# A change to a kernel

A Trainium2 kernel in raw Bass. Each change is traced through the code before it is run; then its result is given, and at the end why.

## The inputs

The reference program's inputs, by name, type and shape:

~~~text
x: float32 [2, 2048, 512]
cond_2048: float32 [2, 1024]
mask_BxSx1_fk1: float32 [2, 2048, 1]
L0_cond_ln_w: float32 [512]
L0_cond_ln_b: float32 [512]
L0_cond_Wq: float32 [512, 512]
L0_cond_bq: float32 [512]
L0_cond_Wk: float32 [512, 512]
L0_cond_bk: float32 [512]
L0_cond_Wv: float32 [512, 512]
L0_cond_bv: float32 [512]
L0_cond_W_emb: float32 [1024, 1024]
L0_cond_b_emb: float32 [1024]
L0_cond_ln2_w: float32 [512]
L0_cond_ln2_b: float32 [512]
L0_cond_W_out: float32 [512, 512]
L0_cond_b_out: float32 [512]
~~~

## The kernel

This version passes the check below. Parts that the changes do not touch are left out, as marked.

~~~python
from contextlib import ExitStack
import concourse.bass as bass
from concourse import mybir
F32 = mybir.dt.float32
F32R = mybir.dt.float32r
U32 = mybir.dt.uint32
I32 = mybir.dt.int32
ALU = mybir.AluOpType
ACT = mybir.ActivationFunctionType
AX_X = mybir.AxisListType.X
P = 128
EPS = 1e-5
MASK_PENALTY = 1e6
RSQRT_SEED = 0x5F3759DF
LEAST = 3.0e38
STAT_STEPS = 20
def cond_linear_attention(nc, x, cond, mask, ln_w, ln_b, wq, bq, wk, bk, wv, bv, w_emb, b_emb,
                          ln2_w, ln2_b, w_out, b_out, out):
    B, S, D = x.shape
    TE = cond.shape[1]
    DH = 64
    NB = D // P
    C = 4 * P
    NT = C // P
    NC = S // C
    NTE = TE // P
    H = D // DH
    YW = P + 2
    YS = 2 * P
    assert NT == 4 and NB == 4 and H == 8 and B == 2 and NC == 4 and NTE == 8
    x_tok = x.rearrange("b (n p) d -> p (b n) d", p=P)
    out_tok = out.rearrange("b (n p) d -> p (b n) d", p=P)
    mask_row = mask.rearrange("b s o -> o (b s)")
    LNW, LNB, BK, LN2W, LN2B, BEMB = 0, NB, 2 * NB, 3 * NB, 4 * NB, 5 * NB
    COND = BEMB + 2 * NB
    ROWS = COND + B * NTE
    with ExitStack() as ctx:
        def sb(name, shape, dt=F32):
            return ctx.enter_context(nc.sbuf_tensor(name, shape, dt))
        def sem(name):
            return ctx.enter_context(nc.semaphore(name))
        ps = ctx.enter_context(nc.psum_tensor("ps", [P, 8, 512], F32))
        A, BB = 0, 4
        wk_hi, wk_lo = sb("wk_hi", [P, NB, D], F32R), sb("wk_lo", [P, NB, D], F32R)
        wq_hi, wq_lo = sb("wq_hi", [P, NB, D], F32R), sb("wq_lo", [P, NB, D], F32R)
        wo_hi, wo_lo = sb("wo_hi", [P, NB, D], F32R), sb("wo_lo", [P, NB, D], F32R)
        wv_sc = sb("wv_sc", [P, NB, D])
        bq_all, bv_all, bo_all = (sb(n, [P, D]) for n in ("bq_all", "bv_all", "bo_all"))
        ident = sb("ident", [P, P])
        ones = sb("ones", [P, P])
        vec_rows = sb("vec_rows", [ROWS, P])
        cols = sb("cols", [P, ROWS])
        semb = sb("semb", [P, NTE, B])
        semb_t = sb("semb_t", [P, B * NTE])
        emb_cols = sb("emb_cols", [P, B, 2 * NB])
        ab = sb("ab", [P, B, 2, NB])
        x_in = sb("x_in", [P, NT, D])
# ... lines 58 to 68 left out
        eq = sb("eq", [P, NC * NT, D])
        g_acc = sb("g_acc", [P, NB, D])
        att = sb("att", [P, NB, YW])
# ... lines 72 to 78 left out
                    "b": sb(n + "_b", [P, NT]), "r": sb(n + "_r", [P, NT]),
                    "shift": sb(n + "_shift", [P, NT])}
        xst, yst = stat_tiles("xst"), [stat_tiles("yst0"), stat_tiles("yst1")]
        go = sb("go", [P, 1])
        res = sb("res", [P, NT, D])
        rec = sb("rec", [P, 2, H])
        eqT, gT = z[:], res[:]
        y = [ekTm[:], x_in[:], ekTm[:], ekTm[:]]
        hT = [(ek_hi[:], ek_lo[:]), (z_hi[:], z_lo[:])]
        u = [kT[:, 0, :], kT[:, 1, :], qs[:, 0, :], qs[:, 1, :]]
        th = [ekT[:, 0, :], ekT[:, 1, :], pen_bias[:, 0, :], pen_bias[:, 1, :]]
        wemb = [kT[:, 0, :], kT[:, 1, :], ekT[:, 0, :], ekT[:, 1, :], pen_bias[:, 0, :], pen_bias[:, 1, :]] + \
            [x_in[:, t, :] for t in range(NT)]
        NW = len(wemb)
        emb_rows = g_acc[0:B, 0:2, :].rearrange("b k d -> b (k d)")
        wk_raw, wq_raw, wv_raw, wo_raw = g_acc[:], ekTm[:], wv_sc[:], res[:]
        bk_rows = qs[:, 0, :]
        lnb_wide = qs[:, 1, :].rearrange("p (c d) -> p c d", c=NB)
        names = """vec_in wk_in wq_in wv_in wo_in bias_in ident0 ident_ok ones_ok vec_ps cols_ok
            lnb_ok bias_ps bk_row_ok bk_ps bk_ok bq_ok wk_hi_ok wq_hi_ok wv_ok wo_hi_ok wk_lo_ok wq_lo_ok wo_lo_ok
            sig_ok semb_step semb_ok emb_ps emb_ok embT_ps embc_ok ab_step att0
            x_ok mask_ok pen_ok penb_ok xstat x_norm z_ok zT_ps zT_hi_ok zT_lo_ok z_hi_ok z_lo_ok
            k_ps k_max k_nmax k_exp k_masked k_shift k_saved k_alpha zs_step
            ek_ps ek_hi_ok ek_lo_ok g_ps g_ok q_ps q_sum q_max q_shift q_exp reset_ok
            rz_ok gT_ps gT_ok att_ps att_step
# ... lines 104 to 108 left out
        wemb_in = [sem(f"wemb_in{n}") for n in range(2 * NTE)]
        def blk(t, n):
            return t[:, n * P:(n + 1) * P]
        block = ctx.enter_context(nc.Block())
        @block.sync
        def _(sp):
            def load_x(i):
                sp.dma_start(x_in[:], x_tok[:, bass.ts(i, NT), :]).then_inc(s["x_ok"], 16)
            def load_mask(i):
                sp.dma_start(mrow[:], mask_row[0:1, bass.ts(i, C)].broadcast_to([P, C])).then_inc(s["mask_ok"], 16)
            def load_res(g, t):
                sp.dma_start(res[:, t, :], x_tok[:, NT * g + t, :]).then_inc(res_in[t], 16)
            def load_wemb(first, end):
                for n in range(first, end):
                    h, t = n // NTE, n % NTE
                    sp.dma_start(wemb[n % NW], w_emb[t * P:(t + 1) * P, h * D:(h + 1) * D]).then_inc(wemb_in[n], 16)
            def next_chunk(i):
                sp.wait_ge(s["z_ok"], NT * i + NT)
                load_x(i + 1)
                sp.wait_ge(s["k_masked"], NB * i + NB)
                load_mask(i + 1)
            for v, at in ((ln_w, LNW), (ln_b, LNB), (bk, BK), (ln2_w, LN2W), (ln2_b, LN2B), (b_emb, BEMB)):
                n = v.shape[0] // P
                sp.dma_start(vec_rows[at:at + n, :], v.rearrange("(c p) -> c p", p=P)).then_inc(s["vec_in"], 16)
            sp.dma_start(vec_rows[COND:ROWS, :], cond.rearrange("b (t p) -> (b t) p", p=P)).then_inc(s["vec_in"], 16)
            load_mask(0)
            for v, to in ((bq, bq_all), (bv, bv_all), (b_out, bo_all)):
                sp.dma_start(to[:], v.rearrange("(o d) -> o d", o=1).broadcast_to([P, D])).then_inc(s["bias_in"], 16)
            sp.dma_start(wo_raw, w_out.rearrange("(c p) n -> p c n", p=P)).then_inc(s["wo_in"], 16)
            for b in range(B):
                i0 = b * NC
                with sp.Fori(0, NC - 1) as c:
                    next_chunk(i0 + c)
                if b == 0:
                    sp.wait_ge(s["k_masked"], NB * NC)
                    sp.wait_ge(s["z_ok"], NT * NC)
                    load_mask(NC)
                    load_wemb(0, NW)
                    sp.wait_ge(s["emb_ps"], 1)
                    load_wemb(NW, 2 * NTE)
                sp.wait_ge(s["att_ps"], b + 1)
                for t in range(NT):
                    load_res(i0, t)
                for g in range(i0, i0 + NC):
                    for t in range(NT):
                        sp.wait_ge(s["o_ok"], NT * g + t + 1)
                        sp.dma_start(out_tok[:, NT * g + t, :], res[:, t, :]).then_inc(stored[t], 16)
                        if g + 1 < i0 + NC:
                            if t:
                                sp.wait_ge(stored[t - 1], 16 * g + 16)
                                load_res(g + 1, t - 1)
                    if g + 1 < i0 + NC:
                        sp.wait_ge(stored[NT - 1], 16 * g + 16)
                        load_res(g + 1, NT - 1)
                    if g == i0 and b + 1 < B:
                        sp.wait_ge(s["ynT_ps"], NB * (g + 2))
                        load_x(i0 + NC)
            for t in range(NT):
                sp.wait_ge(stored[t], 16 * B * NC)
        @block.scalar
        def _(act):
            def copy(o, i, done, scale=1.0):
                act.activation(o, i, ACT.Copy, scale=scale).then_inc(s[done], 1)
            def ln_weight(f):
                return cols[:, LNW + f:LNW + f + 1]
            act.dma_start(x_in[:], x_tok[:, 0:NT, :]).then_inc(s["x_ok"], 16)
            for w, raw, done in ((wk, wk_raw, "wk_in"), (wq, wq_raw, "wq_in"), (wv, wv_raw, "wv_in")):
                act.dma_start(raw, w.rearrange("(c p) n -> p c n", p=P)).then_inc(s[done], 16)
            def normalise_x(i, z_read=False):
                act.wait_ge(s["x_norm"], i + 1)
                for t in range(NT):
                    if z_read:
                        act.wait_ge(s["z_lo_ok"], NT * (i - 1) + t + 1)
                    act.activation(z[:, t, :], x_in[:, t, :], ACT.Identity, bias=xst["shift"][:, t:t + 1],
                                   scale=xst["r"][:, t:t + 1]).then_inc(s["z_ok"], 1)
            def zT_high(i, bank):
                for f in range(NB):
                    act.wait_ge(s["zT_ps"], NB * i + f + 1)
                    copy(zT_hi[:, f, :], ps[:, bank + f, :], "zT_hi_ok")
            def z_high(i):
                for t in range(NT):
                    act.wait_ge(s["z_ok"], NT * i + t + 1)
                    copy(z_hi[:, t, :], z[:, t, :], "z_hi_ok")
            def k_phase(i):
                def pen_with_bias(j):
                    if j < 2:
                        act.wait_ge(s["pen_ok"], i + 1)
                    else:
                        act.wait_ge(s["k_max"], NB * i + j - 1)
                    act.activation(pen_bias[:, j % 2, :], pen[:], ACT.Identity,
                                   bias=cols[:, BK + j:BK + j + 1]).then_inc(s["penb_ok"], 1)
                def exp_k(j):
                    act.wait_ge(s["k_nmax"], NB * i + j + 1)
                    if j >= 2:
                        act.wait_ge(s["k_masked"], NB * i + j - 1)
                    act.activation(ekT[:, j % 2, :], kT[:, j % 2, :], ACT.Exp, bias=nmax[:, j:j + 1],
                                   accum_out=zs_new[:, 0, j:j + 1]).then_inc(s["k_exp"], 1)
                pen_with_bias(0)
                pen_with_bias(1)
                exp_k(0)
                pen_with_bias(2)
                exp_k(1)
                pen_with_bias(3)
                exp_k(2)
                exp_k(3)
            def exp_q(i, c, t):
                act.wait_ge(s["q_shift"], NT * i + t + 1)
                to = eq[:, c * NT + t, :] if isinstance(c, int) else \
                    eq[:, bass.ds(c * NT + t, 1), :].rearrange("p o d -> p (o d)")
                act.activation(to, qs[:, t % 2, :], ACT.Exp).then_inc(s["q_exp"], 1)
            def ek_high(i):
                for t in range(NT):
                    act.wait_ge(s["ek_ps"], NT * i + t + 1)
                    copy(ek_hi[:, t, :], ps[:, A + t, :], "ek_hi_ok")
            def phase1(i, c, first, last):
                if first:
                    z_high(i)
                    k_phase(i)
                else:
                    k_phase(i)
                    act.wait_ge(s["g_ps"], NB * i)
                    z_high(i)
                act.wait_ge(s["k_shift"], i + 1)
                act.activation(alpha[:], dmax[:], ACT.Exp).then_inc(s["k_alpha"], 1)
                exp_q(i, c, 0)
                if not last:
                    act.wait_ge(s["z_hi_ok"], NT * i + NT)
                    normalise_x(i + 1, z_read=True)
                exp_q(i, c, 1)
                if not last:
                    exp_q(i, c, 2)
                    exp_q(i, c, 3)
                    zT_high(i + 1, BB)
                ek_high(i)
            def turn_q(g):
                for j in range(NB):
                    act.wait_ge(s["eqT_ps"], NB * g + j + 1)
                    copy(eqT[:, j, :], ps[:, BB + j, :], "eqT_ok")
            def normalise_y(g):
                act.wait_ge(s["y_norm"], g + 1)
                for t in range(NT):
                    y_t = y[g % NC][:, t, :]
                    act.activation(y_t, y_t, ACT.Identity, bias=yst[g % 2]["shift"][:, t:t + 1],
                                   scale=yst[g % 2]["r"][:, t:t + 1]).then_inc(s["yn_ok"], 1)
            def scale_shift(b, g):
                act.wait_ge(s["ab_step"], 3 * B)
                for f in range(NB):
                    act.wait_ge(s["ynT_ps"], NB * g + f + 1)
                    act.activation(u[f], ps[:, BB + f, :], ACT.Identity, bias=ab[:, b, 1, f:f + 1],
                                   scale=ab[:, b, 0, f:f + 1]).then_inc(s["u_ok"], 1)
                for f in range(NB):
                    act.wait_ge(s["u_ok"], NB * g + f + 1)
                    if g:
                        act.wait_ge(s["h_lo_ok"], NB * (g - 1) + f + 1)
                    act.activation(th[f], u[f], ACT.Tanh, scale=0.5).then_inc(s["th_ok"], 1)
            def h_high(g):
                for f in range(NB):
                    act.wait_ge(s["h_ok"], NB * g + f + 1)
                    copy(hT[g % 2][0][:, f, :], th[f], "h_hi_ok")
            act.wait_ge(s["cols_ok"], 1)
            act.wait_ge(s["wk_in"], 16)
            for f in range(NB):
                copy(wk_hi[:, f, :], wk_raw[:, f, :], "wk_hi_ok", ln_weight(f))
            normalise_x(0)
            act.wait_ge(s["wq_in"], 16)
            for f in range(NB):
                copy(wq_hi[:, f, :], wq_raw[:, f, :], "wq_hi_ok", ln_weight(f))
            zT_high(0, BB)
            act.wait_ge(s["bk_ok"], 1)
            for b in range(B):
                i0 = b * NC
                phase1(i0, 0, True, False)
                if b == 0:
                    act.activation(semb_t[:], cols[:, COND:ROWS], ACT.Tanh, scale=0.5).then_inc(s["sig_ok"], 1)
                    act.wait_ge(s["wo_in"], 16)
                    for f in range(NB):
                        copy(wo_hi[:, f, :], wo_raw[:, f, :], "wo_hi_ok", 0.5)
# ... lines 286 to 288 left out
                with act.Fori(1, NC - 1) as c:
                    phase1(i0 + c, c, False, False)
                phase1(i0 + NC - 1, NC - 1, False, True)
                act.wait_ge(s["z_hi_ok"], NT * (i0 + NC))
                act.wait_ge(s["z_lo_ok"], NT * (i0 + NC))
                turn_q(i0)
                exp_q(i0 + NC - 1, NC - 1, 2)
                act.wait_ge(s["wo_lo_ok"], NB)
                if b:
                    for t in range(NT):
                        act.wait_ge(stored[t], 16 * i0)
                for f in range(NB):
                    act.wait_ge(s["gT_ps"], NB * b + f + 1)
                    copy(gT[:, f, :], ps[:, BB + f, :], "gT_ok")
                exp_q(i0 + NC - 1, NC - 1, 3)
                act.wait_ge(s["y_ps"], NT * (i0 + 1))
                turn_q(i0 + 1)
                normalise_y(i0)
                act.wait_ge(s["y_ps"], NT * (i0 + 2))
                turn_q(i0 + 2)
                scale_shift(b, i0)
                act.wait_ge(s["y_ps"], NT * (i0 + 3))
                turn_q(i0 + 3)
                normalise_y(i0 + 1)
                h_high(i0)
                for g in range(i0 + 1, i0 + NC):
                    scale_shift(b, g)
                    if g + 1 < i0 + NC:
                        normalise_y(g + 1)
                    elif b + 1 < B:
                        act.wait_ge(s["y_ps"], NT * (i0 + NC))
                        normalise_x(i0 + NC)
                    h_high(g)
# ... lines 322 to 325 left out
        def _(pool):
            pool.memset(ident[:], 0.0).then_inc(s["ident0"], 1)
            pool.wait_ge(s["ident0"], 1)
            pool.affine_select(out=ident[:], in_=ident[:], compare_op=ALU.not_equal, fill=1.0, base=0,
                               pattern=[[-1, P]], channel_multiplier=1).then_inc(s["ident_ok"], 1)
            pool.wait_ge(s["bias_in"], 48)
            for b in range(B):
                with pool.Fori(b * NC, b * NC + NC) as i:
                    for t in range(NT):
                        pool.wait_ge(s["z_hi_ok"], NT * i + t + 1)
                        pool.tensor_tensor(z_lo[:, t, :], z[:, t, :], z_hi[:, t, :].bitcast(F32),
                                           ALU.subtract).then_inc(s["z_lo_ok"], 1)
# ... lines 338 to 348 left out
        def _(dve):
            def carry():
                dve.memset(go[:], 0.0)
            def tile_stats(src, st, t, step):
                dve.bn_stats(st["raw"][:, t, :], src[:, t, :]).then_inc(s[step], 1)
            def finish_stats(st, step, base, done, between=lambda k: None):
                n = NT
                def link(ins):
                    nonlocal n
                    n += 1
                    ins.then_inc(s[step], 1)
                def here():
                    between(n - 2 * NT)
                    dve.wait_ge(s[step], base + n)
# ... lines 363 to 385 left out
            def x_stats(i):
                dve.wait_ge(s["x_ok"], 16 * i + 16)
                for t in range(NT):
                    tile_stats(x_in, xst, t, "xstat")
                finish_stats(xst, "xstat", STAT_STEPS * i, "x_norm")
            def penalty(i):
                dve.wait_ge(s["mask_ok"], 16 * i + 16)
                if not isinstance(i, int) or i:
                    dve.wait_ge(s["penb_ok"], NB * i)
                dve.tensor_scalar(pen[:], mrow[:], 1.0, MASK_PENALTY, ALU.subtract, ALU.mult).then_inc(s["pen_ok"], 1)
            def zT_low(i, bank):
                for f in range(NB):
                    dve.wait_ge(s["zT_hi_ok"], NB * i + f + 1)
                    dve.tensor_tensor(zT_lo[:, f, :], ps[:, bank + f, :], zT_hi[:, f, :].bitcast(F32),
                                      ALU.subtract).then_inc(s["zT_lo_ok"], 1)
            def k_phase(i):
                def masked(j):
                    dve.wait_ge(s["k_exp"], NB * i + j + 1)
                    dve.scalar_tensor_tensor(out=ekTm[:, j, :], in0=ekT[:, j % 2, :], scalar=1.0, in1=mrow[:],
                                             op0=ALU.mult, op1=ALU.mult,
                                             accum_out=zs_new[:, 1, j:j + 1]).then_inc(s["k_masked"], 1)
                for j in range(NB):
                    n = NB * i + j + 1
                    dve.wait_ge(s["penb_ok"], n)
                    if j >= 2:
                        dve.wait_ge(s["k_exp"], NB * i + j - 1)
                    dve.wait_ge(s["k_ps"], n)
                    carry()
                    dve.tensor_tensor_reduce(kT[:, j % 2, :], ps[:, BB + j, :], pen_bias[:, j % 2, :], 1.0,
                                             kmax[:, j:j + 1], ALU.add, ALU.max,
                                             kmax_new[:, j:j + 1]).then_inc(s["k_max"], 1)
                    if j:
                        masked(j - 1)
                    dve.wait_ge(s["k_max"], n)
                    dve.tensor_scalar(nmax[:, j:j + 1], kmax_new[:, j:j + 1], -1.0, None, ALU.mult).then_inc(s["k_nmax"], 1)
                masked(NB - 1)
            def g_phase(i):
                for j in range(NB):
                    dve.wait_ge(s["k_alpha"], i + 1)
                    dve.wait_ge(s["g_ps"], NB * i + j + 1)
                    dve.scalar_tensor_tensor(out=g_acc[:, j, :], in0=g_acc[:, j, :], scalar=alpha[:, j:j + 1],
                                             in1=ps[:, A + j, :], op0=ALU.mult, op1=ALU.add).then_inc(s["g_ok"], 1)
            def q_tile(i, t, bank):
                n = NT * i + t + 1
                dve.wait_ge(s["q_ps"], n)
                if t >= 2:
                    dve.wait_ge(s["q_exp"], NT * i + t - 1)
                dve.tensor_tensor(qs[:, t % 2, :], ps[:, bank, :], bq_all[:], ALU.add).then_inc(s["q_sum"], 1)
                q_heads = qs[:, t % 2, :].rearrange("p (h d) -> p h d", h=H)
                dve.wait_ge(s["q_sum"], n)
                dve.tensor_reduce(qmax[:, t % 2, :], q_heads, AX_X, ALU.max).then_inc(s["q_max"], 1)
                dve.wait_ge(s["q_max"], n)
                dve.tensor_tensor(q_heads, q_heads, qmax[:, t % 2, :].unsqueeze(2).broadcast_to([P, H, DH]),
                                  ALU.subtract).then_inc(s["q_shift"], 1)
            def ek_low(i):
                for t in range(NT):
                    dve.wait_ge(s["ek_hi_ok"], NT * i + t + 1)
                    dve.tensor_tensor(ek_lo[:, t, :], ps[:, A + t, :], ek_hi[:, t, :].bitcast(F32),
                                      ALU.subtract).then_inc(s["ek_lo_ok"], 1)
            def phase1(i, first, left):
                k_phase(i)
                if first:
                    x_stats(i + 1)
                else:
                    g_phase(i - 1)
                dve.wait_ge(s["k_max"], NB * i + NB)
                dve.tensor_tensor(dmax[:], kmax[:], kmax_new[:], ALU.subtract).then_inc(s["k_shift"], 1)
                dve.wait_ge(s["k_shift"], i + 1)
                dve.tensor_copy(kmax[:], kmax_new[:]).then_inc(s["k_saved"], 1)
                dve.wait_ge(s["k_alpha"], i + 1)
                dve.wait_ge(s["k_masked"], NB * i + NB)
                dve.tensor_tensor(zs[:], zs[:], alpha[:].unsqueeze(1).broadcast_to([P, 2, NB]), ALU.mult).then_inc(s["zs_step"], 1)
                dve.wait_ge(s["zs_step"], 2 * i + 1)
                dve.tensor_tensor(zs[:], zs[:], zs_new[:], ALU.add).then_inc(s["zs_step"], 1)
                q_tile(i, 0, BB)
                q_tile(i, 1, BB + 1)
                if left:
                    q_tile(i, 2, BB + 2)
                    q_tile(i, 3, BB + 3)
                    zT_low(i + 1, BB)
                ek_low(i)
                if left:
                    penalty(i + 1)
                if left > 1:
                    x_stats(i + 2)
            def reset(b):
                if b:
                    dve.wait_ge(s["g_ok"], NB * NC * b)
                    dve.wait_ge(s["k_saved"], NC * b)
                    dve.wait_ge(s["att_step"], 6 * b)
                    dve.wait_ge(s["embT_ps"], 1)
                dve.memset(kmax[:], -LEAST)
                dve.memset(zs[:], 0.0)
                dve.memset(g_acc[:], 0.0).then_inc(s["reset_ok"], 1)
                dve.wait_ge(s["reset_ok"], b + 1)
            def condition_scale():
                dve.wait_ge(s["embT_ps"], 1)
                for b in range(B):
                    dve.tensor_tensor(emb_cols[:, b, :], ps[:, BB + 3, 0:2 * B * NB].rearrange("p (c b) -> p b c", b=B)[:, b, :],
                                      cols[:, BEMB:BEMB + 2 * NB], ALU.add).then_inc(s["embc_ok"], 1)
                dve.wait_ge(s["embc_ok"], B)
                for b in range(B):
                    for k, w in ((0, LN2W), (1, LN2B)):
                        dve.scalar_tensor_tensor(out=ab[:, b, k, :], in0=emb_cols[:, b, 0:NB], scalar=1.0,
                                                 in1=cols[:, w:w + NB], op0=ALU.add, op1=ALU.mult).then_inc(s["ab_step"], 1)
                    dve.wait_ge(s["ab_step"], 3 * b + 2)
                    dve.tensor_tensor(ab[:, b, 1, :], ab[:, b, 1, :], emb_cols[:, b, NB:2 * NB],
                                      ALU.add).then_inc(s["ab_step"], 1)
            def att_blocks(b):
                dve.wait_ge(s["zs_step"], 2 * NC * (b + 1))
                dve.reciprocal(rz[:], zs[:, 0, :]).then_inc(s["rz_ok"], 1)
                rows = [slice(DH * h, DH * h + DH) for h in range(2)]
                part = [pen[r, 0:NB * DH].rearrange("p (q d) -> p q d", q=NB) for r in rows]
                def of_head(t, h):
                    return t[rows[h], :].rearrange("p (q h d) -> p q h d", q=NB, h=2)[:, :, h, :]
                for h, r in enumerate(rows):
                    dve.tensor_tensor(part[h], of_head(bv_all, h), zs[r, 1, :].unsqueeze(2).broadcast_to([DH, NB, DH]),
                                      ALU.mult).then_inc(s["att_step"], 1)
                dve.wait_ge(s["rz_ok"], b + 1)
                dve.wait_ge(s["att_ps"], b + 1)
                dve.wait_ge(s["att_step"], 6 * b + 2)
                for h in range(2):
                    dve.tensor_tensor(part[h], part[h], of_head(ps[:, A + 1, :], h), ALU.add).then_inc(s["att_step"], 1)
                dve.wait_ge(s["att_step"], 6 * b + 4)
                for h, r in enumerate(rows):
                    dve.tensor_tensor(att[r, :, DH * h:DH * h + DH], part[h],
                                      rz[r, :].unsqueeze(2).broadcast_to([DH, NB, DH]), ALU.mult).then_inc(s["att_step"], 1)
            def y_tile(g, t):
                n = NT * g + t + 1
                tile = ps[:, A + 2 * (t % 2):A + 2 * (t % 2) + 2, :].rearrange("p k (q c) -> p (k q) c", c=YS)
                rec_t = rec[:, t % 2, :].rearrange("p (q h) -> p q h", h=2)
                dve.wait_ge(s["y_ps"], n)
                if n > 2:
                    dve.wait_ge(s["y_ok"], n - 2)
                dve.reciprocal(rec_t, tile[:, :, P:YW]).then_inc(s["y_rec"], 1)
                dve.wait_ge(s["y_rec"], n)
                dve.tensor_tensor(y[g % NC][:, t, :].rearrange("p (q h d) -> p q h d", q=NB, h=2),
                                  tile[:, :, 0:P].rearrange("p q (h d) -> p q h d", h=2),
                                  rec_t.unsqueeze(3).broadcast_to([P, NB, 2, DH]), ALU.mult).then_inc(s["y_ok"], 1)
            def y_tile_stats(g, t):
                dve.wait_ge(s["y_ok"], NT * g + t + 1)
                tile_stats(y[g % NC], yst[g % 2], t, "ystat")
            def y_finish(g, between=lambda k: None):
                finish_stats(yst[g % 2], "ystat", STAT_STEPS * g, "y_norm", between)
            def y_with_stats(g):
                for t in range(NT + 1):
                    if t < NT:
                        y_tile(g, t)
                    if t:
                        y_tile_stats(g, t - 1)
            def every(steps, do):
                return lambda k: do(k // steps) if k % steps == 0 and k // steps < 4 else None
            def silu_block(g, f):
                dve.wait_ge(s["th_ok"], NB * g + f + 1)
                dve.scalar_tensor_tensor(out=th[f], in0=th[f], scalar=1.0, in1=u[f],
                                         op0=ALU.add, op1=ALU.mult).then_inc(s["h_ok"], 1)
            def out_tile(g, t):
                dve.wait_ge(s["o_ps"], NT * g + t + 1)
                dve.wait_ge(s["res_b"], NT * g + t + 1)
                dve.tensor_tensor(res[:, t, :], ps[:, BB + t, :], res[:, t, :], ALU.add).then_inc(s["o_ok"], 1)
            dve.memset(ones[:], 1.0).then_inc(s["ones_ok"], 1)
            dve.memset(att[:], 0.0).then_inc(s["att0"], 1)
            dve.wait_ge(s["att0"], 1)
            dve.memset(att[0:DH, :, P:P + 1], 1.0).then_inc(s["att0"], 1)
            dve.memset(att[DH:P, :, P + 1:P + 2], 1.0).then_inc(s["att0"], 1)
            dve.wait_ge(s["vec_ps"], 1)
            dve.tensor_copy(cols[:], ps[:, 0, 0:ROWS]).then_inc(s["cols_ok"], 1)
            dve.wait_ge(s["cols_ok"], 1)
            dve.wait_ge(s["ones_ok"], 1)
            for f in range(NB):
                dve.tensor_scalar(lnb_wide[:, f, :], ones[:], cols[:, LNB + f:LNB + f + 1], None,
                                  ALU.mult).then_inc(s["lnb_ok"], 1)
            x_stats(0)
            def low_weights(raw, hi, lo, got, ok):
                for f in range(NB):
                    dve.wait_ge(s[got], f + 1)
                    dve.scalar_tensor_tensor(out=lo[:, f, :], in0=raw[:, f, :], scalar=cols[:, LNW + f:LNW + f + 1],
                                             in1=hi[:, f, :].bitcast(F32), op0=ALU.mult, op1=ALU.subtract).then_inc(s[ok], 1)
            dve.wait_ge(s["bias_ps"], 1)
            dve.tensor_copy(bk_rows, ps[:, 1, :]).then_inc(s["bk_row_ok"], 1)
            low_weights(wk_raw, wk_hi, wk_lo, "wk_hi_ok", "wk_lo_ok")
            dve.wait_ge(s["bk_ps"], 1)
            dve.tensor_tensor(cols[:, BK:BK + NB], cols[:, BK:BK + NB],
                              ps[:, 3, :].rearrange("p (j c) -> p j c", j=NB)[:, :, 0], ALU.add).then_inc(s["bk_ok"], 1)
            penalty(0)
            zT_low(0, BB)
            low_weights(wq_raw, wq_hi, wq_lo, "wq_hi_ok", "wq_lo_ok")
            dve.wait_ge(s["bias_in"], 48)
            dve.wait_ge(s["bias_ps"], 3)
            dve.tensor_tensor(bq_all[:], bq_all[:], ps[:, 2, :], ALU.add).then_inc(s["bq_ok"], 1)
            dve.tensor_tensor(bv_all[:], bv_all[:], ps[:, 0, :], ALU.add).then_inc(s["bq_ok"], 1)
            dve.wait_ge(s["bq_ok"], 2)
            for b in range(B):
                i0 = b * NC
                reset(b)
                phase1(i0, True, 2)
                if b == 0:
                    for f in range(NB):
                        dve.wait_ge(s["wo_hi_ok"], f + 1)
                        dve.scalar_tensor_tensor(out=wo_lo[:, f, :], in0=wo_raw[:, f, :], scalar=0.5,
                                                 in1=wo_hi[:, f, :].bitcast(F32), op0=ALU.mult,
                                                 op1=ALU.subtract).then_inc(s["wo_lo_ok"], 1)
                    dve.wait_ge(s["sig_ok"], 1)
# ... lines 589 to 599 left out
                if b == 0:
                    dve.wait_ge(s["emb_ps"], 1)
                    dve.tensor_copy(emb_rows[:, 0:D], ps[0:B, A, :]).then_inc(s["emb_ok"], 1)
                q_tile(i0 + NC - 1, 3, A + 3)
                att_blocks(b)
                y_with_stats(i0)
                if b == 0:
                    y_finish(i0)
                    dve.wait_ge(s["emb_ps"], 2)
                    dve.tensor_copy(emb_rows[:, D:2 * D], ps[0:B, A, :]).then_inc(s["emb_ok"], 1)
                    for t in range(NT):
                        y_tile(i0 + 1, t)
                    condition_scale()
                else:
                    y_finish(i0, every(3, lambda t: y_tile(i0 + 1, t)))
                for t in range(NT):
                    y_tile_stats(i0 + 1, t)
                y_finish(i0 + 1, every(3, lambda t: y_tile(i0 + 2, t)))
                for t in range(NT):
                    silu_block(i0, t)
                for t in range(NT):
                    y_tile_stats(i0 + 2, t)
                y_finish(i0 + 2, every(3, lambda t: silu_block(i0 + 1, t)))
                for t in range(NT):
# ... lines 624 to 631 left out
                    silu_block(i0 + 3, t)
                for t in range(NT):
                    out_tile(i0 + 2, t)
                if b + 1 < B:
                    penalty(i0 + NC)
                    zT_low(i0 + NC, A)
                for t in range(NT):
                    out_tile(i0 + 3, t)
        @block.tensor
        def _(pe):
            def split_product(o, a, bb, start, stop):
                pe.matmul(o, a[0], bb[0], start=start, stop=False)
                pe.matmul(o, a[0], bb[1], start=False, stop=False)
                return pe.matmul(o, a[1], bb[0], start=False, stop=stop)
            def turn(o, i):
                return pe.transpose(o, i, ident[0:i.shape[0], 0:i.shape[0]])
            def turn_z(i, bank, free):
                pe.wait_ge(s["z_ok"], NT * i + NT)
                for f in range(NB):
                    free(f)
                    for t in range(NT):
                        last = turn(blk(ps[:, bank + f, :], t), blk(z[:, t, :], f))
                    last.then_inc(s["zT_ps"], 1)
            def products_k(i, free):
                for j in range(NB):
# ... lines 657 to 662 left out
                    last.then_inc(s["k_ps"], 1)
            def products_q(i, t, bank):
                for f in range(NB):
                    last = split_product(ps[:, bank, :], (blk(zT_hi[:, f, :], t), blk(zT_lo[:, f, :], t)),
                                         (wq_hi[:, f, :], wq_lo[:, f, :]), f == 0, f == NB - 1)
                last.then_inc(s["q_ps"], 1)
            def products_all_q(i):
                for t in range(NT):
                    pe.wait_ge(s["k_max"], NB * i + t + 1)
                    products_q(i, t, BB + t)
            def turn_k(i):
                pe.wait_ge(s["k_masked"], NB * i + NB)
                for t in range(NT):
                    for j in range(NB):
                        last = turn(blk(ps[:, A + t, :], j), blk(ekTm[:, j, :], t))
                    last.then_inc(s["ek_ps"], 1)
            def products_g(i):
                for t in range(NT):
                    pe.wait_ge(s["z_lo_ok"], NT * i + t + 1)
                    pe.wait_ge(s["ek_lo_ok"], NT * i + NT)
                    for j in range(NB):
                        last = split_product(ps[:, A + j, :], (blk(ek_hi[:, t, :], j), blk(ek_lo[:, t, :], j)),
                                             (z_hi[:, t, :], z_lo[:, t, :]), t == 0, t == NT - 1)
                        if t == NT - 1:
                            last.then_inc(s["g_ps"], 1)
            def turn_q(g, free):
                pe.wait_ge(s["q_exp"], NT * g + NT)
                for j in range(NB):
                    free(j)
                    for t in range(NT):
                        last = turn(blk(ps[:, BB + j, :], t), blk(eq[:, (g % NC) * NT + t, :], j))
                    last.then_inc(s["eqT_ps"], 1)
            def products_y(g):
                pe.wait_ge(s["eqT_ok"], NB * g + NB)
                for t in range(NT):
                    if NT * g + t > 1:
                        pe.wait_ge(s["y_ok"], NT * g + t - 1)
                    for q in range(NB):
                        bank, at = A + 2 * (t % 2) + q // 2, (q % 2) * YS
                        last = pe.matmul(ps[:, bank, at:at + YW], blk(eqT[:, q, :], t), att[:, q, :], start=True, stop=True)
                    last.then_inc(s["y_ps"], 1)
            def turn_y(g, free):
                pe.wait_ge(s["yn_ok"], NT * g + NT)
                for f in range(NB):
                    free(f)
                    for t in range(NT):
                        last = turn(blk(ps[:, BB + f, :], t), blk(y[g % NC][:, t, :], f))
                    last.then_inc(s["ynT_ps"], 1)
            def products_out(g, free):
                for t in range(NT):
# ... lines 713 to 719 left out
                    last.then_inc(s["o_ps"], 1)
            def condition(h, bank):
                for t in range(NTE):
                    n = NTE * h + t
                    pe.wait_ge(wemb_in[n], 16)
                    last = pe.matmul(ps[0:B, bank, :], semb[:, t, :], wemb[n % NW], start=(t == 0), stop=(t == NTE - 1))
                last.then_inc(s["emb_ps"], 1)
            def ready(name, n):
                return lambda k: pe.wait_ge(s[name], n + k)
            pe.wait_ge(s["ident_ok"], 1)
            pe.wait_ge(s["vec_in"], 7 * 16)
            turn(ps[:, 0, 0:ROWS], vec_rows[:]).then_inc(s["vec_ps"], 1)
            pe.wait_ge(s["lnb_ok"], NB)
            for bank, raw, got in ((1, wk_raw, "wk_in"), (2, wq_raw, "wq_in")):
                pe.wait_ge(s[got], 16)
                for f in range(NB):
                    last = pe.matmul(ps[:, bank, :], lnb_wide[:, f, :], raw[:, f, :], start=(f == 0), stop=(f == NB - 1))
                last.then_inc(s["bias_ps"], 1)
            pe.wait_ge(s["bk_row_ok"], 1)
            for j in range(NB):
                last = turn(blk(ps[:, 3, :], j), blk(bk_rows, j))
            last.then_inc(s["bk_ps"], 1)
            turn_z(0, BB, lambda f: None)
            pe.wait_ge(s["cols_ok"], 1)
            pe.wait_ge(s["wv_in"], 16)
            for f in range(NB):
                last = pe.matmul(ps[:, 0, :], lnb_wide[:, f, :], wv_raw[:, f, :], start=(f == 0), stop=(f == NB - 1))
            last.then_inc(s["bias_ps"], 1)
            pe.wait_ge(s["wk_lo_ok"], NB)
            for b in range(B):
                i0 = b * NC
# ... lines 751 to 758 left out
                with pe.Fori(1, NC - 1) as c:
# ... lines 760 to 762 left out
                    products_all_q(i)
                    pe.wait_ge(s["g_ok"], NB * i)
                    turn_z(i + 1, BB, ready("q_sum", NT * i + 1))
                    turn_k(i)
# ... lines 767 to 828 left out
_INS = ["x", "cond_2048", "mask_BxSx1_fk1"] + ["L0_cond_" + n for n in (
    "ln_w", "ln_b", "Wq", "bq", "Wk", "bk", "Wv", "bv", "W_emb", "b_emb", "ln2_w", "ln2_b", "W_out", "b_out")]
def kernel(**inputs):
# ... lines 832 to 837 left out
    for name in _INS:
        a = _np.ascontiguousarray(inputs[name])
        arrays[f"in_{name}_dram"] = a
        args.append(nc.dram_tensor(f"in_{name}_dram", a.shape, _mybir.dt.from_np(a.dtype), kind="ExternalInput").ap())
    shape = _np.shape(inputs["x"])
    args.append(nc.dram_tensor("out_dram", shape, _mybir.dt.float32, kind="ExternalOutput").ap())
# ... lines 844 to 847 left out
~~~

## The check

Each version is built for the chip and then run in the instruction-level simulator with its race detector on. The run must end, and the outputs must be finite and agree with the reference within bounds. A version can fail by a data race, a semaphore race, a deadlock, NaN or inf, wrong values, a read of memory that it has not written, or a refusal by the build. The simulator fills memory that was never written with NaN and refuses most reads of bytes that still belong to an earlier tile.

## Change 1, to the kernel above

~~~diff
--- before.py
+++ after.py
@@ -34,6 +34,7 @@
     LNW, LNB, BK, LN2W, LN2B, BEMB = 0, NB, 2 * NB, 3 * NB, 4 * NB, 5 * NB
     COND = BEMB + 2 * NB
     ROWS = COND + B * NTE
+    FIRST = BK
     with ExitStack() as ctx:
         def sb(name, shape, dt=F32):
             return ctx.enter_context(nc.sbuf_tensor(name, shape, dt))
@@ -47,8 +48,8 @@
         wv_sc = sb("wv_sc", [P, NB, D])
         bq_all, bv_all, bo_all = (sb(n, [P, D]) for n in ("bq_all", "bv_all", "bo_all"))
         ident = sb("ident", [P, P])
-        ones = sb("ones", [P, P])
-        vec_rows = sb("vec_rows", [ROWS, P])
+        ln_rows = sb("ln_rows", [FIRST, P])
+        vec_rows = sb("vec_rows", [ROWS - FIRST, P])
         cols = sb("cols", [P, ROWS])
         semb = sb("semb", [P, NTE, B])
         semb_t = sb("semb_t", [P, B * NTE])
@@ -82,7 +83,9 @@
         go = sb("go", [P, 1])
         res = sb("res", [P, NT, D])
         rec = sb("rec", [P, 2, H])
-        eqT, gT = z[:], res[:]
+        gT = res[:]
+        def eqT(g):
+            return g_acc[:] if g == NC + 1 else z[:]
         y = [ekTm[:], x_in[:], ekTm[:], ekTm[:]]
         hT = [(ek_hi[:], ek_lo[:]), (z_hi[:], z_lo[:])]
         u = [kT[:, 0, :], kT[:, 1, :], qs[:, 0, :], qs[:, 1, :]]
@@ -93,8 +96,9 @@
         emb_rows = g_acc[0:B, 0:2, :].rearrange("b k d -> b (k d)")
         wk_raw, wq_raw, wv_raw, wo_raw = g_acc[:], ekTm[:], wv_sc[:], res[:]
         bk_rows = qs[:, 0, :]
+        ones = eq[:, 0, 0:P]
         lnb_wide = qs[:, 1, :].rearrange("p (c d) -> p c d", c=NB)
-        names = """vec_in wk_in wq_in wv_in wo_in bias_in ident0 ident_ok ones_ok vec_ps cols_ok
+        names = """ln_in vec_in wk_in wq_in wv_in wo_in bias_in ident0 ident_ok ones_ok vec_ps cols_ok
             lnb_ok bias_ps bk_row_ok bk_ps bk_ok bq_ok wk_hi_ok wq_hi_ok wv_ok wo_hi_ok wk_lo_ok wq_lo_ok wo_lo_ok
             sig_ok semb_step semb_ok emb_ps emb_ok embT_ps embc_ok ab_step att0
             x_ok mask_ok pen_ok penb_ok xstat x_norm z_ok zT_ps zT_hi_ok zT_lo_ok z_hi_ok z_lo_ok
@@ -127,10 +131,12 @@
                 load_x(i + 1)
                 sp.wait_ge(s["k_masked"], NB * i + NB)
                 load_mask(i + 1)
-            for v, at in ((ln_w, LNW), (ln_b, LNB), (bk, BK), (ln2_w, LN2W), (ln2_b, LN2B), (b_emb, BEMB)):
+            for v, at in ((ln_w, LNW), (ln_b, LNB)):
+                sp.dma_start(ln_rows[at:at + NB, :], v.rearrange("(c p) -> c p", p=P)).then_inc(s["ln_in"], 16)
+            for v, at in ((bk, BK), (ln2_w, LN2W), (ln2_b, LN2B), (b_emb, BEMB)):
                 n = v.shape[0] // P
-                sp.dma_start(vec_rows[at:at + n, :], v.rearrange("(c p) -> c p", p=P)).then_inc(s["vec_in"], 16)
-            sp.dma_start(vec_rows[COND:ROWS, :], cond.rearrange("b (t p) -> (b t) p", p=P)).then_inc(s["vec_in"], 16)
+                sp.dma_start(vec_rows[at - FIRST:at - FIRST + n, :], v.rearrange("(c p) -> c p", p=P)).then_inc(s["vec_in"], 16)
+            sp.dma_start(vec_rows[COND - FIRST:, :], cond.rearrange("b (t p) -> (b t) p", p=P)).then_inc(s["vec_in"], 16)
             load_mask(0)
             for v, to in ((bq, bq_all), (bv, bv_all), (b_out, bo_all)):
                 sp.dma_start(to[:], v.rearrange("(o d) -> o d", o=1).broadcast_to([P, D])).then_inc(s["bias_in"], 16)
@@ -176,6 +182,8 @@
                 act.dma_start(raw, w.rearrange("(c p) n -> p c n", p=P)).then_inc(s[done], 16)
             def normalise_x(i, z_read=False):
                 act.wait_ge(s["x_norm"], i + 1)
+                if z_read:
+                    act.wait_ge(s["z_hi_ok"], NT * i)
                 for t in range(NT):
                     if z_read:
                         act.wait_ge(s["z_lo_ok"], NT * (i - 1) + t + 1)
@@ -224,6 +232,7 @@
                 if first:
                     z_high(i)
                     k_phase(i)
+                    normalise_x(i + 1, z_read=True)
                 else:
                     k_phase(i)
                     act.wait_ge(s["g_ps"], NB * i)
@@ -231,19 +240,21 @@
                 act.wait_ge(s["k_shift"], i + 1)
                 act.activation(alpha[:], dmax[:], ACT.Exp).then_inc(s["k_alpha"], 1)
                 exp_q(i, c, 0)
-                if not last:
-                    act.wait_ge(s["z_hi_ok"], NT * i + NT)
-                    normalise_x(i + 1, z_read=True)
-                exp_q(i, c, 1)
-                if not last:
+                if last:
+                    ek_high(i)
+                    exp_q(i, c, 1)
+                else:
+                    if not first:
+                        normalise_x(i + 1, z_read=True)
+                    exp_q(i, c, 1)
                     exp_q(i, c, 2)
+                    zT_high(i + 1, BB)
                     exp_q(i, c, 3)
-                    zT_high(i + 1, BB)
-                ek_high(i)
+                    ek_high(i)
             def turn_q(g):
                 for j in range(NB):
                     act.wait_ge(s["eqT_ps"], NB * g + j + 1)
-                    copy(eqT[:, j, :], ps[:, BB + j, :], "eqT_ok")
+                    copy(eqT(g)[:, j, :], ps[:, BB + j, :], "eqT_ok")
             def normalise_y(g):
                 act.wait_ge(s["y_norm"], g + 1)
                 for t in range(NT):
@@ -270,10 +281,10 @@
             for f in range(NB):
                 copy(wk_hi[:, f, :], wk_raw[:, f, :], "wk_hi_ok", ln_weight(f))
             normalise_x(0)
+            zT_high(0, BB)
             act.wait_ge(s["wq_in"], 16)
             for f in range(NB):
                 copy(wq_hi[:, f, :], wq_raw[:, f, :], "wq_hi_ok", ln_weight(f))
-            zT_high(0, BB)
             act.wait_ge(s["bk_ok"], 1)
             for b in range(B):
                 i0 = b * NC
@@ -292,7 +303,6 @@
                 act.wait_ge(s["z_hi_ok"], NT * (i0 + NC))
                 act.wait_ge(s["z_lo_ok"], NT * (i0 + NC))
                 turn_q(i0)
-                exp_q(i0 + NC - 1, NC - 1, 2)
                 act.wait_ge(s["wo_lo_ok"], NB)
                 if b:
                     for t in range(NT):
@@ -300,16 +310,18 @@
                 for f in range(NB):
                     act.wait_ge(s["gT_ps"], NB * b + f + 1)
                     copy(gT[:, f, :], ps[:, BB + f, :], "gT_ok")
+                exp_q(i0 + NC - 1, NC - 1, 2)
                 exp_q(i0 + NC - 1, NC - 1, 3)
-                act.wait_ge(s["y_ps"], NT * (i0 + 1))
+                if b == 0:
+                    act.wait_ge(s["y_ps"], NT * (i0 + 1))
                 turn_q(i0 + 1)
                 normalise_y(i0)
                 act.wait_ge(s["y_ps"], NT * (i0 + 2))
                 turn_q(i0 + 2)
                 scale_shift(b, i0)
+                normalise_y(i0 + 1)
                 act.wait_ge(s["y_ps"], NT * (i0 + 3))
                 turn_q(i0 + 3)
-                normalise_y(i0 + 1)
                 h_high(i0)
                 for g in range(i0 + 1, i0 + NC):
                     scale_shift(b, g)
@@ -444,9 +456,7 @@
                                       ALU.subtract).then_inc(s["ek_lo_ok"], 1)
             def phase1(i, first, left):
                 k_phase(i)
-                if first:
-                    x_stats(i + 1)
-                else:
+                if not first:
                     g_phase(i - 1)
                 dve.wait_ge(s["k_max"], NB * i + NB)
                 dve.tensor_tensor(dmax[:], kmax[:], kmax_new[:], ALU.subtract).then_inc(s["k_shift"], 1)
@@ -466,11 +476,10 @@
                 ek_low(i)
                 if left:
                     penalty(i + 1)
-                if left > 1:
+                if left > 1 and not first:
                     x_stats(i + 2)
             def reset(b):
                 if b:
-                    dve.wait_ge(s["g_ok"], NB * NC * b)
                     dve.wait_ge(s["k_saved"], NC * b)
                     dve.wait_ge(s["att_step"], 6 * b)
                     dve.wait_ge(s["embT_ps"], 1)
@@ -543,17 +552,17 @@
                 dve.wait_ge(s["o_ps"], NT * g + t + 1)
                 dve.wait_ge(s["res_b"], NT * g + t + 1)
                 dve.tensor_tensor(res[:, t, :], ps[:, BB + t, :], res[:, t, :], ALU.add).then_inc(s["o_ok"], 1)
-            dve.memset(ones[:], 1.0).then_inc(s["ones_ok"], 1)
+            dve.memset(ones, 1.0).then_inc(s["ones_ok"], 1)
             dve.memset(att[:], 0.0).then_inc(s["att0"], 1)
             dve.wait_ge(s["att0"], 1)
             dve.memset(att[0:DH, :, P:P + 1], 1.0).then_inc(s["att0"], 1)
             dve.memset(att[DH:P, :, P + 1:P + 2], 1.0).then_inc(s["att0"], 1)
             dve.wait_ge(s["vec_ps"], 1)
-            dve.tensor_copy(cols[:], ps[:, 0, 0:ROWS]).then_inc(s["cols_ok"], 1)
+            dve.tensor_copy(cols[:, 0:FIRST], ps[:, 0, 0:FIRST]).then_inc(s["cols_ok"], 1)
             dve.wait_ge(s["cols_ok"], 1)
             dve.wait_ge(s["ones_ok"], 1)
             for f in range(NB):
-                dve.tensor_scalar(lnb_wide[:, f, :], ones[:], cols[:, LNB + f:LNB + f + 1], None,
+                dve.tensor_scalar(lnb_wide[:, f, :], ones, cols[:, LNB + f:LNB + f + 1], None,
                                   ALU.mult).then_inc(s["lnb_ok"], 1)
             x_stats(0)
             def low_weights(raw, hi, lo, got, ok):
@@ -564,6 +573,9 @@
             dve.wait_ge(s["bias_ps"], 1)
             dve.tensor_copy(bk_rows, ps[:, 1, :]).then_inc(s["bk_row_ok"], 1)
             low_weights(wk_raw, wk_hi, wk_lo, "wk_hi_ok", "wk_lo_ok")
+            dve.wait_ge(s["vec_ps"], 2)
+            dve.tensor_copy(cols[:, FIRST:ROWS], ps[:, 0, 0:ROWS - FIRST]).then_inc(s["cols_ok"], 1)
+            dve.wait_ge(s["cols_ok"], 2)
             dve.wait_ge(s["bk_ps"], 1)
             dve.tensor_tensor(cols[:, BK:BK + NB], cols[:, BK:BK + NB],
                               ps[:, 3, :].rearrange("p (j c) -> p j c", j=NB)[:, :, 0], ALU.add).then_inc(s["bk_ok"], 1)
@@ -575,10 +587,12 @@
             dve.tensor_tensor(bq_all[:], bq_all[:], ps[:, 2, :], ALU.add).then_inc(s["bq_ok"], 1)
             dve.tensor_tensor(bv_all[:], bv_all[:], ps[:, 0, :], ALU.add).then_inc(s["bq_ok"], 1)
             dve.wait_ge(s["bq_ok"], 2)
+            reset(0)
+            x_stats(1)
             for b in range(B):
                 i0 = b * NC
-                reset(b)
                 phase1(i0, True, 2)
+                x_stats(i0 + 2)
                 if b == 0:
                     for f in range(NB):
                         dve.wait_ge(s["wo_hi_ok"], f + 1)
@@ -603,18 +617,16 @@
                 q_tile(i0 + NC - 1, 3, A + 3)
                 att_blocks(b)
                 y_with_stats(i0)
-                if b == 0:
-                    y_finish(i0)
+                y_finish(i0)
+                if b == 0:
                     dve.wait_ge(s["emb_ps"], 2)
                     dve.tensor_copy(emb_rows[:, D:2 * D], ps[0:B, A, :]).then_inc(s["emb_ok"], 1)
-                    for t in range(NT):
-                        y_tile(i0 + 1, t)
+                y_with_stats(i0 + 1)
+                if b == 0:
                     condition_scale()
-                else:
-                    y_finish(i0, every(3, lambda t: y_tile(i0 + 1, t)))
-                for t in range(NT):
-                    y_tile_stats(i0 + 1, t)
-                y_finish(i0 + 1, every(3, lambda t: y_tile(i0 + 2, t)))
+                y_finish(i0 + 1)
+                for t in range(NT):
+                    y_tile(i0 + 2, t)
                 for t in range(NT):
                     silu_block(i0, t)
                 for t in range(NT):
@@ -635,6 +647,8 @@
                 if b + 1 < B:
                     penalty(i0 + NC)
                     zT_low(i0 + NC, A)
+                    reset(b + 1)
+                    x_stats(i0 + NC + 1)
                 for t in range(NT):
                     out_tile(i0 + 3, t)
         @block.tensor
@@ -679,8 +693,9 @@
             def products_g(i):
                 for t in range(NT):
                     pe.wait_ge(s["z_lo_ok"], NT * i + t + 1)
-                    pe.wait_ge(s["ek_lo_ok"], NT * i + NT)
                     for j in range(NB):
+                        if t == 0:
+                            pe.wait_ge(s["ek_lo_ok"], NT * i + j + 1)
                         last = split_product(ps[:, A + j, :], (blk(ek_hi[:, t, :], j), blk(ek_lo[:, t, :], j)),
                                              (z_hi[:, t, :], z_lo[:, t, :]), t == 0, t == NT - 1)
                         if t == NT - 1:
@@ -699,7 +714,7 @@
                         pe.wait_ge(s["y_ok"], NT * g + t - 1)
                     for q in range(NB):
                         bank, at = A + 2 * (t % 2) + q // 2, (q % 2) * YS
-                        last = pe.matmul(ps[:, bank, at:at + YW], blk(eqT[:, q, :], t), att[:, q, :], start=True, stop=True)
+                        last = pe.matmul(ps[:, bank, at:at + YW], blk(eqT(g)[:, q, :], t), att[:, q, :], start=True, stop=True)
                     last.then_inc(s["y_ps"], 1)
             def turn_y(g, free):
                 pe.wait_ge(s["yn_ok"], NT * g + NT)
@@ -727,8 +742,8 @@
             def ready(name, n):
                 return lambda k: pe.wait_ge(s[name], n + k)
             pe.wait_ge(s["ident_ok"], 1)
-            pe.wait_ge(s["vec_in"], 7 * 16)
-            turn(ps[:, 0, 0:ROWS], vec_rows[:]).then_inc(s["vec_ps"], 1)
+            pe.wait_ge(s["ln_in"], 2 * 16)
+            turn(ps[:, 0, 0:FIRST], ln_rows[:]).then_inc(s["vec_ps"], 1)
             pe.wait_ge(s["lnb_ok"], NB)
             for bank, raw, got in ((1, wk_raw, "wk_in"), (2, wq_raw, "wq_in")):
                 pe.wait_ge(s[got], 16)
@@ -740,7 +755,10 @@
                 last = turn(blk(ps[:, 3, :], j), blk(bk_rows, j))
             last.then_inc(s["bk_ps"], 1)
             turn_z(0, BB, lambda f: None)
+            pe.wait_ge(s["vec_in"], 5 * 16)
             pe.wait_ge(s["cols_ok"], 1)
+            turn(ps[:, 0, 0:ROWS - FIRST], vec_rows[:]).then_inc(s["vec_ps"], 1)
+            pe.wait_ge(s["cols_ok"], 2)
             pe.wait_ge(s["wv_in"], 16)
             for f in range(NB):
                 last = pe.matmul(ps[:, 0, :], lnb_wide[:, f, :], wv_raw[:, f, :], start=(f == 0), stop=(f == NB - 1))
~~~

### Trace

1. Hunks in diff order.
 - `FIRST = BK` (8); `ones` tensor removed, `ln_rows` [8,P] added, `vec_rows` shortened by 8 rows.
 - `eqT` becomes a function: `g_acc` for g = NC+1 = 5, `z` otherwise. `ones` becomes `eq[:, 0, 0:P]`. Semaphore `ln_in` added.
 - SP: two loads on `ln_in`, five on `vec_in`.
 - Act: `normalise_x` gains a wait on `z_hi_ok`; phase1 is reordered; `zT_high(0, BB)` comes before wq; the tail has `exp_q` 2 moved, a `y_ps` wait made b == 0 only, and `normalise_y(i0+1)` moved up.
 - DVE: `x_stats` leaves phase1's `first` branch and becomes `x_stats(1)`, `x_stats(i0 + 2)` and `x_stats(i0 + NC + 1)`; `reset(0)` hoisted, `reset(b + 1)` moved to the end of the previous batch, its `g_ok` wait dropped; `cols` copied in two parts; y phases less interleaved.
 - PE: `products_g` waits per j on `ek_lo_ok`; `eqT(g)`; the vector turn split in two through bank 0.

2. Split vectors. SP puts ln_w and ln_b in `ln_rows` rows 0..3 and 4..7, `ln_in` = 32, which PE awaits as `2 * 16`. The rest: 4 + 4 + 4 + 8 + 16 = 36 rows at `at - FIRST`, where COND - 8 = 20 and ROWS - 8 = 36, so it fits; five loads give `vec_in` = 80, as awaited. Is bank 0 overwritten before DVE has read it? PE waits `cols_ok` 1 before the second turn and `cols_ok` 2 before the wv product. DVE waits `vec_ps` 2 before copying. Who reads the late columns? `cols[:, BK...]` is read by DVE after its own `cols_ok` 2, and by Act after `bk_ok`. Closed.

3. Can this startup stall? DVE reaches `vec_ps` 2 after `low_weights(wk...)`, which needs `wk_hi_ok` from Act, which needs `cols_ok` 1. PE reaches the second turn after `turn_z(0)`, which needs `z_ok` 4, from Act's `normalise_x(0)`, from `x_stats(0)`, earlier on DVE. `bk_row_ok` is also earlier. Act's earlier `zT_high(0)` needs only `zT_ps`, which PE gives before waiting on `vec_in`. No cycle.

4. `ones` in `eq`. DVE's memset writes it under `ones_ok`, awaited before `lnb_wide`. The first `exp_q(0, 0, 0)` overwrites `eq[:, 0, :]` after `q_shift` 1, from DVE much later, after PE used `lnb_ok`. Ordered.

5. `products_g`: t = 0, j waits `ek_lo_ok` 4i+j+1, and writes bank A+j, whose last reader is `ek_low` tile j. By j = 3 all four tiles are complete, so t = 1..3 read finished `ek_hi`/`ek_lo`. At t = 0 only tile 0 is read, present at j = 0. Closed by that wait.

6. Act phase1 order. First: `normalise_x(1, z_read=True)` needs `x_norm` 2 and overwrites z. `x_stats(1)` now precedes phase1 on DVE. It needs `x_ok` 32: SP's `next_chunk(0)` loads x(1) after `z_ok` 4, from Act's startup. z's readers: PE's turn (`zT_ps` 4 awaited in `zT_high(0)`), Act's `z_high` (`z_hi_ok` 4) and Pool (`z_lo_ok` per tile). Good. `zT_high(i+1)` before `exp_q(i, c, 3)`: PE needs `q_sum` 4i+4, and `q_tile` 3 needs `q_exp` 4i+2, already given by tiles 0 and 1. No stall.

7. `x_stats(i0 + 2)` for b = 0 needs `x_ok` 48: SP has load_x(1), then `k_masked` 4 and load_mask(1), then `z_ok` 8 (given in phase1(0)) and load_x(2). Met.

8. `eqT(5)` in `g_acc`: Act writes it after `gT_ps` 8, so PE's turn of g_acc is complete; DVE's last `g_phase` precedes that turn through the left-out PE lines. No third reset exists. `turn_q(6)` into z waits `y_ps` 24, after every product on z for g = 4. Closed.

9. `reset(1)` moved. Dropped wait: `g_ok` 16. `att_step` 6 comes after `att_ps` 1, which stands on the turned G, so the accumulation should be finished; part of that chain is left out. `embT_ps` 1 covers emb_rows. These waits are all satisfied by batch 0's own work. No stall here.

10. Now `x_stats(i0 + NC + 1)` at b = 0: i0 + NC + 1 = 5. Its first line is `dve.wait_ge(s["x_ok"], 16 * i + 16)`, that is `x_ok` >= 96. Who gives the increments? Act's first load: 16. SP's `Fori(0, NC - 1)` for b = 0: c = 0, 1, 2, load_x(1..3): 64 in total. At g = 0, `load_x(i0 + NC)`: load_x(4), 80. The sixth is load_x(5), in `next_chunk(4)`, at c = 0 of b = 1.

11. When does SP get there? It must leave b = 0's store loop, with g = 3: `sp.wait_ge(s["o_ok"], NT * g + t + 1)`, i.e. `o_ok` >= 13, 14, 15, 16. These come only from `out_tile(i0 + 3, t)` on DVE. The new DVE text reads `reset(b + 1)`, `x_stats(i0 + NC + 1)`, then `for t in range(NT): out_tile(i0 + 3, t)`. So DVE waits for `x_ok` 96 before making `o_ok` 13, while SP waits for `o_ok` 13 before issuing the load that makes 96.

12. Could something else break the cycle? `load_x` is defined on SP and printed calls are the ones counted. An extra load hidden on another queue would upset the passing count, where x_stats(i) expects exactly i + 1 loads and `next_chunk(4)` itself loads x(5). Before the change x_stats(5) stood in phase1(4), after batch 0's out_tiles, so SP could proceed. A conditional guard is absent: `if b + 1 < B` holds at b = 0. Each queue runs its waits in program order, so no other schedule avoids it.

13. Remaining: y phases. `y_finish(i0)` then `y_with_stats(i0 + 1)`: y_tile(1, t) needs eqT(1), turned by Act before `normalise_y(0)`, after `y_ps` 4. `condition_scale` needs `embT_ps`, and Act awaits `ab_step` only in scale_shift. `y_tile(i0 + 2, t)` needs turn_q(2), before scale_shift. No second cycle appears. Parts of `finish_stats` and `products_out` are left out and not relied on.

14. Weighing: no data race or unwritten read was found ahead of this. The wait on `x_ok` 96 against `o_ok` 13 is a certain cycle between DVE and SP at the end of batch 0, on every schedule. The forecast is a deadlock.

Verdict before the run: it deadlocks (chance of passing: 3 in 100).

### Result

The version deadlocked.

~~~text
DeadlockException: Deadlock detected!
simulate(): machine quiescent with 24 timeline(s) still parked — deadlock:
  core 0 I-1262: parked on SemWait { wait: SyncWait { sync_type: semaphore, id: 144, ant_name: Some("z_hi_ok"), wait_mode: sem_ge_reg, wait_value: None, wait_reg: Some("Pool_tmp_1259") }, receive_overhead_ns: 35 }
  core 0 I-167: parked on SemWait { wait: SyncWait { sync_type: semaphore, id: 186, ant_name: Some("o_ok"), wait_mode: sem_ge_imm, wait_value: Some(13), wait_reg: None }, receive_overhead_ns: 0 }
  core 0 I-2351: parked on SemWait { wait: SyncWait { sync_type: semaphore, id: 134, ant_name: Some("x_ok"), wait_mode: sem_ge_imm, wait_value: Some(96), wait_reg: None }, receive_overhead_ns: 7 }
[cut]
~~~

## Trying a fix

Steps 10 to 12 found it: I-2351, parked on `x_ok` 96, is DVE's early `x_stats(i0 + NC + 1)`; I-167, on `o_ok` 13, is SP's store wait. The statistics must follow the `out_tile(i0 + 3, t)` calls; only that line moves. The message is cut.

~~~diff
--- before.py
+++ after.py
@@ -649,7 +649,8 @@
                     zT_low(i0 + NC, A)
                     reset(b + 1)
+                for t in range(NT):
+                    out_tile(i0 + 3, t)
+                if b + 1 < B:
                     x_stats(i0 + NC + 1)
-                for t in range(NT):
-                    out_tile(i0 + 3, t)
         @block.tensor
         def _(pe):
~~~

DVE now gives `o_ok` 13 to 16 first, so SP can leave the store loop. SP's next wait, `z_ok` 20, comes from `normalise_x(4)`, which Act issues before `h_high(3)`; then `load_x(5)` makes `x_ok` 96. That load also follows the last reads of the old x and `xst`. `x_stats(5)` still precedes `phase1(4)`. The remaining risk is batch 1, which the deadlock hid, with `eqT(5)` in `g_acc` and left-out waits. Chance of passing: 84 in 100.

The patched version passed the check.

The run bears out the cause: with `out_tile(i0 + 3, t)` ahead of `x_stats(i0 + NC + 1)` both batches finish and agree with the reference, though the patched version was not run on a chip. The patch cures the cycle. It gives up only the early place of x_stats(5) before those output tiles; `reset(1)` stays early and x_stats(5) still precedes phase1(4). No other hunk was tested alone. The try's `z_ok` 20 also rests on left-out DVE lines: `normalise_x(4)` waits for `x_norm` 5, and the call `x_stats(4)` that gives it is not printed.

## Why change 1 failed

The rule comes from the code and the message: each queue meets its waits in program order, so a wait must not stand ahead of the work that lets another queue issue the increment it needs. Before change 1 the order of the calls gave this, with x_stats(5) inside phase1(4). The Trainium skill's page "Debugging Trainium Hangs" lists unsatisfiable semaphore waits as a cause of hangs, so a chip would hang too (not run).

The trace in hindsight. Steps 10 and 11 decided it, and they hold. Steps 8 and 9 leaned partly on left-out PE lines, for the turn of `g_acc` and the dropped `g_ok` wait. Step 12 ruled out a hidden extra load from the printed calls and the expected count, and the parked wait agrees. The patched version keeps those parts of change 1, and its pass under the same check turned up no fault there; that settles nothing about the chip.

To carry over. When a wait is moved earlier on one engine, count the increments issued by then, and check whether the queue that issues the missing one is itself waiting, directly or through other queues, for work that the engine does after the moved wait.
